# Three attention layers with a feed-forward layer and an expert tail

A Trainium2 kernel in raw Bass, and a series of changes to it. Each change is traced through the code, then its result is given.

A setup stage transposes weights and builds constants; then `layers_stage` runs 48 units, 16 each of self, cross and sigmoid attention, as a software pipeline in which every engine walks the same `ORDER[p]` word list and `LEAD` says which unit a word serves. For each unit, q and k are split into three bf16 parts and copied by DMA into one of four `qstack` and `kstack` slots; TensorE multiplies them into `sT`, ScalarE applies the exponential or sigmoid into one of four `probs` buffers, and TensorE multiplies these by the values into `o_bank`. Projections and transposes pass through two `ring_bank` banks, evacuated under `ring_empty`, and through `copy_bank`, evacuated by ScalarE. Explicit semaphores order all engines; most count finished jobs, so that a wait is a job number plus one, and those of the DMAs rise by 16 per copy. A tail stage adds a last attention and the experts, and stores the result.

## The inputs

The reference program's inputs, by name, type and shape:

~~~text
x: float32 [16, 256, 256]
ctx_768: float32 [16, 120, 192]
L0_attn_in_proj_w: float32 [768, 256]
L0_attn_out_proj_w: float32 [256, 256]
L0_attn_ln_gamma: float32 [256]
L0_attn_ln_beta: float32 [256]
L0_xattn_wq: float32 [256, 256]
L0_xattn_bq: float32 [256]
L0_xattn_wk: float32 [256, 192]
L0_xattn_bk: float32 [256]
L0_xattn_wv: float32 [256, 192]
L0_xattn_bv: float32 [256]
L0_xattn_wo: float32 [256, 256]
L0_xattn_bo: float32 [256]
L0_ffn_kernel: float32 [256, 256]
L0_ffn_bias: float32 [256]
L0_ffn_a: float32 [256, 16]
L0_ffn_b: float32 [16, 256]
L1_attn_q_w: float32 [256, 256]
L1_attn_q_b: float32 [256]
L1_attn_k_w: float32 [256, 256]
L1_attn_k_b: float32 [256]
L1_attn_v_w: float32 [256, 256]
L1_attn_v_b: float32 [256]
L1_attn_o_w: float32 [256, 256]
L1_attn_o_b: float32 [256]
L1_attn_qn_scale: float32 [256]
L1_attn_kn_scale: float32 [256]
L1_xattn_Wq: float32 [256, 256]
L1_xattn_bq: float32 [256]
L1_xattn_Wk: float32 [192, 256]
L1_xattn_bk: float32 [256]
L1_xattn_Wv: float32 [192, 256]
L1_xattn_bv: float32 [256]
L1_ffn_expert_weights: float32 [64, 256, 256]
L1_ffn_hyperplanes: float32 [256, 6]
~~~

## The kernel

This version passes the check below. Parts that the changes do not touch are left out, as marked.

~~~python
from contextlib import ExitStack
import numpy as np
import concourse.bass as bass
from concourse import mybir
ALU = mybir.AluOpType
ACT = mybir.ActivationFunctionType
F32 = mybir.dt.float32
BF16 = mybir.dt.bfloat16
I32 = mybir.dt.int32
AX_X = mybir.AxisListType.X
P = 128
B = 16
S = 256
D = 256
H = 16
HD = D // H
TT = S // P
KT = D // P
SC = 120
C = 192
HH = P // HD
BF_PARTS = 3
PAIRS = [(0, 0), (0, 1), (1, 0), (0, 2), (2, 0), (1, 1)]
STACK = len(PAIRS) * HD
STACK_M = STACK + BF_PARTS
EPS_LN = 1e-5
EPS_RMS = 1e-8
EPS_RENORM = 1e-8
NB = 6
E_COUNT = 64
CHUNKS = B * TT
SLOTS = 4
W_NAMES = ["in_q", "in_k", "in_v", "in_o", "x_q", "x_k", "x_v", "x_o", "l_q", "l_k", "l_v", "l_o"]
# ... lines 34 to 44 left out
class StageSemaphores:
    def __init__(self, nc):
        self.nc, self.held = nc, []
    def __enter__(self):
        return self
    def new(self, name):
        self.held.append(self.nc.alloc_semaphore(name))
        return self.held[-1]
# ... lines 53 to 55 left out
def setup_stage(nc, t, d):
    with ExitStack() as ctx:
        stage_sems = ctx.enter_context(StageSemaphores(nc))
        sem = lambda name: stage_sems.new(name)
        sb = lambda name, shape, dt: ctx.enter_context(nc.sbuf_tensor(name, shape, dt))
# ... lines 61 to 77 left out
        ps = [ctx.enter_context(nc.psum_tensor(f"setup_ps{i}", [P, 2, D], F32)) for i in range(4)]
# ... lines 79 to 104 left out
        def _(sp):
            for j, name in enumerate(W_NAMES):
                src = w_src[name]
                sp.dma_start(raw[:, j, :, 0:src.shape[1]], src.rearrange("(t p) f -> p t f", p=P)).then_inc(w_in, 16)
            for j, name in enumerate(("x_bv", "l_bq", "l_bk", "l_bv")):
                sp.dma_start(rows[0:1, j, :], d[name].rearrange("(a n) -> a n", a=1)).then_inc(small_in, 16)
            for name in ("x_bo", "l_bo", "ffn_bias"):
                sp.dma_start(rows3[name][0:1, :], d[name].rearrange("(a n) -> a n", a=1)).then_inc(small_in, 16)
            with nc.allow_non_contiguous_dma(reason="a vector of 256 spread over partitions"):
                for j, name in enumerate(("ln_gamma", "ln_beta", "qn", "kn")):
                    sp.dma_start(cols[:, j, :], d[name].rearrange("(t p) -> p t", p=P)).then_inc(small_in, 16)
                for name in ("x_bq", "x_bk"):
                    for m in range(KT):
                        sp.dma_start(t["col_" + name][:, m:m + 1],
                                      d[name].rearrange("(m h c) -> m c h", h=HH, c=HD)[m]).then_inc(small_in, 16)
                for name in ("c_bq", "c_bk"):
                    sp.dma_start(t["col_" + name][:, :], d[name].rearrange("(t p) -> p t", p=P)).then_inc(small_in, 16)
            sp.dma_start(ffn_w[:, :, :], d["ffn_w"].rearrange("(t p) f -> p t f", p=P)).then_inc(small_in, 16)
            sp.dma_start(lora_a[:, :, :], d["ffn_a"].rearrange("(t p) f -> p t f", p=P)).then_inc(small_in, 16)
            sp.dma_start(lora_b[:, :], d["ffn_b"]).then_inc(small_in, 16)
            sp.dma_start(t["hyper"][:, :, :], d["hyper"].rearrange("(t p) f -> p t f", p=P)).then_inc(small_in, 16)
            sp.dma_start(t["cos"][:, :], d["cos"]).then_inc(small_in, 16)
            sp.dma_start(t["sin"][:, :], d["sin"]).then_inc(small_in, 16)
            sp.wait_ge(x_in, 64)
            sp.wait_ge(small_in, 16 * 23)
        @block.scalar
        def _(act):
            act.wait_ge(w_in, 16 * len(W_NAMES))
            x_v = d["x"].rearrange("b (t p) f -> p (b t) f", p=P)
            for q in range(4):
                n = CHUNKS // 4
                act.dma_start(t["x"][:, q * n * D:(q + 1) * n * D].rearrange("p (c f) -> p c f", f=D),
                             x_v[:, q * n:(q + 1) * n, :]).then_inc(x_in, 16)
            for j, name in enumerate(W_NAMES):
                if name[-1] in "vo":
                    act.wait_ge(w_ps, j + 1)
                    for k, rows_k in enumerate((P, C - P if name == "x_v" else P)):
                        i = act.activation(t["wT"][0:rows_k, j, k, :], ps[j % 4][0:rows_k, k, :], ACT.Identity)
                    i.then_inc(w_out_act, 1)
        @block.gpsimd
        def _(pool):
            ident, ident_bf = t["ident"], t["ident_bf"]
            pool.memset(ident[:, :], 0.0).then_inc(ident0, 1)
            pool.memset(ident_bf[:, :], 0.0).then_inc(ident0, 1)
            pool.wait_ge(ident0, 2)
            for m in (ident, ident_bf):
                pool.affine_select(out=m[:, :], in_=m[:, :], compare_op=ALU.not_equal, fill=1.0, base=0,
                                   pattern=[[-1, P]], channel_multiplier=1).then_inc(ident_ok, 1)
            constants = [(k[STACK:STACK_M, :], 1.0) for k in t["kstack"]]
            for v in t["v"]:
                constants += [(v[:, :, :, HD + 1:32], 0.0), (v[:, :, :, HD:HD + 1], 1.0)]
            for i, (buf, value) in enumerate(constants):
                pool.wait_ge(ident_ok, 2 + i)
                pool.memset(buf, value).then_inc(ident_ok, 1)
            pool.wait_ge(ident_ok, 2 + len(constants))
            pool.wait_ge(amax_ok, 1)
            pool.partition_all_reduce(amax_all[:, :], amax[:, :], P, bass.bass_isa.ReduceOp.max).then_inc(amax_red, 1)
        @block.vector
        def _(dve):
# ... lines 164 to 216 left out
            dve.tensor_reduce(amax[:, :], ffn_w[:, :, :].rearrange("p t f -> p (t f)"), AX_X, ALU.max,
                              apply_absolute_value=True).then_inc(amax_ok, 1)
            dve.wait_ge(amax_red, 1)
            link(dve.tensor_scalar(step7[:, :], amax_all[:, :], 1.0 / 7.0, None, ALU.mult))
# ... lines 221 to 226 left out
            dve.wait_ge(aT_ps, 1)
            dve.tensor_copy(lora_aT[:, :, :], ps[2][0:HD, 0, :].rearrange("p (k c) -> p k c", k=KT)).then_inc(aT_ok, 1)
            dve.wait_ge(ab_ps, 1)
            dve.tensor_tensor(t["ffn"][:, :, :], quant[:, :, :], ps[3][:, :, :], ALU.add)
        @block.tensor
        def _(pe):
            ident = t["ident"]
            pe.wait_ge(ident_ok, 2)
            for j, name in enumerate(W_NAMES):
                pe.wait_ge(w_in, 16 * len(W_NAMES))
                if j >= 4:
                    pe.wait_ge(w_out if name[-1] in "qk" else w_out_act, (j - 4) // 4 * 2 + j % 2 + 1)
                kk = [(0, P), (1, C - P)] if name in ("x_k", "x_v") else [(0, P), (1, P)]
                for k, rows_k in kk:
                    for e in range(2):
                        i = pe.transpose(ps[j % 4][0:rows_k, k, e * P:(e + 1) * P],
                                         raw[:, j, e, k * P:k * P + rows_k], ident[:, :])
                i.then_inc(w_ps, 1)
            pe.wait_ge(w_out, len(W_NAMES) // 2)
            pe.wait_ge(w_out_act, len(W_NAMES) // 2)
            pe.wait_ge(beta_ok, 1)
            for j in range(2):
                for m in range(KT):
                    for k in range(KT):
                        pe.matmul(ps[2][:, 0, j * KT + m:j * KT + m + 1], t["wT"][:, j, k, m * P:(m + 1) * P],
                                  cols[:, 1, k:k + 1], start=(k == 0), stop=(k == KT - 1))
            for k in range(KT):
                i = pe.matmul(ps[3][:, 0, :], beta_bc[:, k, :], t["wT"][:, 2, k, :], start=(k == 0), stop=(k == KT - 1))
            i.then_inc(bias_ps, 1)
            pe.wait_ge(small_in, 16 * 23)
            pe.wait_ge(ones_ok, 1)
            srcs = [rows[0:1, j, :] for j in range(4)] + [rows3[n][0:1, :] for n in ("x_bo", "l_bo", "ffn_bias")]
            for j, src in enumerate(srcs):
                if j >= 2:
                    pe.wait_ge(bcast_out, j - 1)
                pe.matmul(ps[j % 2][:, 0, :], ones[0:1, :], src, start=True, stop=True).then_inc(bcast_ps, 1)
            pe.wait_ge(bias_out, 1)
            for k in range(KT):
                i = pe.transpose(ps[2][0:HD, 0, k * P:(k + 1) * P], lora_a[:, k, :], ident[:, :])
            i.then_inc(aT_ps, 1)
            pe.wait_ge(aT_ok, 1)
            for k in range(KT):
                i = pe.matmul(ps[3][:, k, :], lora_aT[:, k, :], lora_b[:, :], start=True, stop=True)
            i.then_inc(ab_ps, 1)
KINDS = ("self", "cross", "sigmoid")
UNITS = len(KINDS) * B
FIRST, LAST = -4, UNITS + 1
FFN_LAG = 26
COPY_DMAS = len(PAIRS) * 16
ORDERS = {
    "self": """
        np sT0 s qa s qb p0q dq0 s sT1 s pv2 e0 pv3 o1 e1 s
        ka s kb p0k dk0 oT1 sT2 s e2 p1q dq1 p2q dq2 sT3 e3 nT p1k dk1 s p2k dk2 va rows vb s
        pv0 pv1 o0 s aT s sT4 e4 s z cl s sT5 e5 oT0 xb s
        sT6 e6 pa st fac cx pb s sT7 e7 s""",
    "cross": """
        np sT0 qa qb p0q dq0 sT1 s pv2 e0 pv3 o1 e1 s
        ka kb p0k dk0 oT1 s p1q dq1 nT p1k dk1 s va fr vb p2q dq2 p2k dk2 rows rope_q rope_k
        sT2 e2 aT s sT3 fxb fz pv0 pv1 cx s o0 e3 xb cl
        s pa z st fst fac ffac pb s qT oT0 fa fb kT""",
    "sigmoid": """
        sT0 qa qb rope_q sT1 p0q dq0 pv2 e0 pv3 o1 e1 ka kb rope_k
        sT2 p1q dq1 p0k dk0 fr oT1 e2 sT3 va vb rows p1k dk1 p2q dq2 e3
        pv0 pv1 o0 aT p2k dk2 sT4 fxb st fz e4 sT5 pa z pb e5 xb
        sT6 fst fac ffac qT e6 fa fb sT7 oT0 kT e7""",
}
LEAD = {"sT": 0, "e": 0, "pv": 0, "va": 1, "vb": 1, "nT": 1, "np": 1, "s": 2, "qa": 3, "qb": 3, "ka": 3, "kb": 3, "rope_q": 3,
        "rope_k": 3, "z": 4, "rows": 4, "xb": 4, "cx": 4, "cl": 5, "qT": 3, "kT": 3, "o1": -1, "oT1": -1, "aT": -1,
        "pa": -1, "pb": -1, "st": -2, "fac": -2, "o0": 0, "oT0": 0}
FFN = {"fr": 0, "fxb": 0, "fz": 0, "fa": 0, "fb": 0, "fst": -1, "ffac": -1}
def kind_of(u):
    return KINDS[u // B]
def chunks_of(u):
    return 4 if kind_of(u) == "cross" else 4 * TT
def maxima_of(u):
    return {"self": TT * H * S // 512, "cross": TT * H // 4, "sigmoid": 0}[kind_of(u)]
# ... lines 303 to 306 left out
def jobs_of(p):
    kind = kind_of(min(max(p, 0), UNITS - 1))
    seen, out = {"s": 0}, []
    for word in ORDERS[kind].split():
        job, i = word, 0
        if word[0:2] in ("sT", "pv") or word in ("o0", "o1", "oT0", "oT1") or word[0] == "e":
            job, i = word[:-1], int(word[-1])
        if job in FFN:
# ... lines 315 to 344 left out
PERIODS = range(FIRST, LAST + 1)
ORDER = {p: jobs_of(p) for p in PERIODS}
# ... lines 347 to 349 left out
def layers_stage(nc, t, d):
# ... lines 351 to 364 left out
    with ExitStack() as ctx:
        stage_sems = ctx.enter_context(StageSemaphores(nc))
        sem = lambda name: stage_sems.new("l_" + name)
        sb = lambda name, shape, dt: ctx.enter_context(nc.sbuf_tensor("l_" + name, shape, dt))
# ... lines 369 to 373 left out
        parts = {w: [[sb(f"{w}part{p}{i}", [P, KT * S], BF16) for i in range(BF_PARTS)] for p in range(2)] for w in "qk"}
        probs = [sb(f"probs{i}", [P, 4 * S], F32) for i in range(4)]
        o_sb = [sb(f"o{i}", [P, 2, S], F32) for i in range(2)]
        dsum = sb("dsum", [P, TT, 8], F32)
        rden = [sb(f"rden{i}", [P, TT, 8], F32) for i in range(2)]
        attn = sb("attn", [P, TT, D], F32)
        attnT = sb("attnT", [P, KT, S], F32)
        cx = [sb(f"cx{i}", [SC, C], F32) for i in range(2)]
        cxT = [sb(f"cxT{i}", [P, 2, SC], F32) for i in range(3)]
        tok = {"q": sb("tokq", [P, TT * D], F32), "k": sb("tokk", [P, TT * D], F32)}
        tok_sin = sb("tok_sin", [P, TT * D], F32)
        nmax = [sb(f"nmax{i}", [P, TT, H], F32) for i in range(2)]
        nrest = sb("nrest", [P, TT, H], F32)
        nparts = sb("nparts", [P, TT, BF_PARTS, H], BF16)
        nT = sb("nT", [BF_PARTS * H, S], BF16)
        qstack, kstack, v = t["qstack"], t["kstack"], t["v"]
        sT = [ctx.enter_context(nc.psum_tensor(f"l_sT{i}", [P, 4 * S], F32)) for i in range(2)]
        ring_bank = [ctx.enter_context(nc.psum_tensor(f"l_ring{i}", [P, 512], F32)) for i in range(2)]
        copy_bank = ctx.enter_context(nc.psum_tensor("l_copy", [P, 512], F32))
        o_bank = ctx.enter_context(nc.psum_tensor("l_o", [P, 2, S], F32))
        ring_full, ring_empty = sem("ring_full"), sem("ring_empty")
        copy_full, copy_empty = sem("copy_full"), sem("copy_empty")
        sT_ps, p_ok = sem("sT_ps"), sem("p_ok")
        pv_ps, o_ok = sem("pv_ps"), sem("o_ok")
        rows_ok, xb_ok, stats_ok, factors_ok = sem("rows_ok"), sem("xb_ok"), sem("stats_ok"), sem("factors_ok")
        n_ok, n_dma = sem("n_ok"), sem("n_dma")
        cx_dma = [sem(f"cx_dma{i}") for i in range(2)]
        stack_dma = {w: [sem(f"{w}_dma{i}") for i in range(2)] for w in "qk"}
        first_ok = {w: {False: sem(w + "_first"), True: sem(w + "_first_sig")} for w in "qk"}
        rest_ok = {w: {False: sem(w + "_rest"), True: sem(w + "_rest_sig")} for w in "qk"}
        second_ok = {w: sem(w + "_second") for w in "qk"}
        third_ok = {w: {False: sem(w + "_third"), True: sem(w + "_third_sig")} for w in "qk"}
        tok_ok = {w: sem("tok_" + w) for w in "qk"}
        rot_ok = {w: sem("rot_" + w) for w in "qk"}
        dve_own, pool_own = sem("dve_own"), sem("pool_own")
        block = ctx.enter_context(nc.Block())
        def width(u):
            return SC if kind_of(u) == "cross" else S
        def sig(u):
            return kind_of(u) == "sigmoid"
        def nth(u):
            return u - 2 * B + 1 if sig(u) else u + 1
        def copies_of(u):
            return COPY_DMAS * (u // 2 + 1)
        def last_chunk(u):
            return chunk["sT", u, chunks_of(u) - 1]
        def batch_cols(u):
# ... lines 421 to 425 left out
        W = {"self": 0, "cross": 4, "sigmoid": 8}
        def pv_of(g):
            _, u, c = chunk_list[g]
            return "pv", u, c * 4 // chunks_of(u)
# ... lines 430 to 443 left out
                    factor_counts[kind_of(u), u % B] = total
                elif job == "ffac":
                    total += TT
                    factor_counts["ffn", u] = total
        @block.sync
        def _(sp):
            def load_context(u):
                if u - 2 >= B:
                    sp.wait_ge(copy_full, copied["cx", u - 2, 0] + 1)
                sp.dma_start(cx[u % 2][:, :], d["ctx"][u - B]).then_inc(cx_dma[u % 2], 16)
            def stack_rows(w, part, u):
                if w + str(part) in ("q0", "k0") and u >= SLOTS:
                    sp.wait_ge(sT_ps, last_chunk(u - SLOTS) + 1)
                ready = second_ok[w] if part == 1 else (first_ok if part == 0 else third_ok)[w][sig(u)]
                sp.wait_ge(ready, u + 1 if part == 1 else nth(u))
                stack = (qstack if w == "q" else kstack)[u % SLOTS]
                wd = S if w == "q" else width(u)
                for r, pair in enumerate(PAIRS):
                    if pair["qk".index(w)] == part:
                        dst = stack[r * HD:(r + 1) * HD, 0:H * wd].rearrange("c (h x) -> c h x", h=HH)
                        sp.dma_start(dst, parts[w][u % 2][part][:, 0:KT * wd]).then_inc(stack_dma[w][u % 2], 16)
            for p in PERIODS:
                for job, u, i in ORDER[p]:
                    if job == "cl":
                        load_context(u)
                    elif job[0] == "d":
                        stack_rows(job[1], int(job[2]), u)
        def first_part(eng, w, u):
            wd = KT * (S if w == "q" else width(u))
            eng.wait_ge(copy_empty, copied[(w + "T" if sig(u) else w + "b"), u, 0] + 1)
            if u >= 2:
                eng.wait_ge(stack_dma[w][u % 2], copies_of(u - 2))
            src, first = whole[w][:, 0:wd], parts[w][u % 2][0][:, 0:wd]
            eng.tensor_copy(first, src).then_inc(first_ok[w][sig(u)], 1)
            eng.wait_ge(first_ok[w][sig(u)], nth(u))
            eng.tensor_tensor(src, src, first, ALU.subtract).then_inc(rest_ok[w][sig(u)], 1)
        def third_part(eng, w, u):
            wd = KT * (S if w == "q" else width(u))
            eng.wait_ge(second_ok[w], u + 1)
            p3 = parts[w][u % 2]
            eng.tensor_tensor(p3[2][:, 0:wd], whole[w][:, 0:wd], p3[1][:, 0:wd], ALU.subtract).then_inc(third_ok[w][sig(u)], 1)
        @block.gpsimd
        def _(pool):
# ... lines 487 to 519 left out
            def maximum_parts(u):
                pool.wait_ge(ring_empty, ring["s", u, maxima_of(u) - 1] + 1)
                if u > 0:
                    pool.wait_ge(copy_full, copied["nT", u - 1, 0] + 1)
# ... lines 524 to 537 left out
            for p in PERIODS:
# ... lines 539 to 541 left out
                for job, u, i in ORDER[p]:
                    if job == "np":
                        maximum_parts(u)
                    elif job == "fac":
                        after_unit(u)
                    elif job == "ffac":
                        after_linear(u)
                    elif job in ("p0q", "p0k") and not sig(u):
                        first_part(pool, job[2], u)
                    elif job in ("p2q", "p2k") and not sig(u):
                        third_part(pool, job[2], u)
                    elif job == "xb":
                        add_bias(job, u, t["bc_l_o" if sig(u) else "bc_x_o"])
                    elif job == "fxb":
                        add_bias(job, u, t["bc_ffn"])
                    elif job in ("rope_q", "rope_k"):
                        rotate(job[-1], u)
        @block.scalar
        def _(act):
            def exponentials(u, c):
                g = chunk["sT", u, c]
                act.wait_ge(sT_ps, g + 1)
                if g >= 4:
                    act.wait_ge(pv_ps, pv[pv_of(g - 4)] + 1)
                kp = SC if kind_of(u) == "cross" else P
                act.activation(probs[g % 4][0:kp, :], sT[g % 2][0:kp, :], ACT.Sigmoid if sig(u) else ACT.Exp,
                               scale=HD ** -0.5).then_inc(p_ok, 1)
            def copy_out(job, u):
                act.wait_ge(copy_full, copied[job, u, 0] + 1)
            def transposed_rows(u):
                copy_out("z", u)
                act.activation(zT[u % 3][:, :, :].rearrange("p k s -> p (k s)"), copy_bank[:, :], ACT.Identity).then_inc(copy_empty, 1)
            def transposed_linear_rows(b):
                copy_out("fz", b)
                act.activation(ffn_zT[:, :, :].rearrange("p k s -> p (k s)"), copy_bank[:, :], ACT.Identity).then_inc(copy_empty, 1)
            def transposed_context(u):
                copy_out("cx", u)
                act.activation(cxT[u % 3][:, 0, :], copy_bank[:, 0:SC], ACT.Identity)
                act.activation(cxT[u % 3][0:C - P, 1, :], copy_bank[0:C - P, SC:2 * SC], ACT.Identity).then_inc(copy_empty, 1)
            def projected(w, u):
                copy_out(w + "b", u)
                if u > 0:
                    act.wait_ge(third_ok[w][False], nth(u - 1))
                wd = S if w == "q" else width(u)
                col = t[("col_x_b" if kind_of(u) == "cross" else "col_in_") + w]
                for j in range(KT):
                    i = act.activation(whole[w][:, j * wd:(j + 1) * wd], copy_bank[:, j * wd:(j + 1) * wd], ACT.Identity,
                                       bias=col[:, j:j + 1])
                i.then_inc(copy_empty, 1)
            def rotated(w, u):
                copy_out(w + "T", u)
                act.wait_ge(third_ok[w][sig(u - 1)], nth(u - 1))
                act.activation(whole[w][:, :], copy_bank[:, :], ACT.Identity).then_inc(copy_empty, 1)
            def second_part(w, u):
                act.wait_ge(rest_ok[w][sig(u)], nth(u))
                wd = KT * (S if w == "q" else width(u))
                act.activation(parts[w][u % 2][1][:, 0:wd], whole[w][:, 0:wd], ACT.Identity).then_inc(second_ok[w], 1)
            def maxima_rows(u):
# ... lines 600 to 605 left out
                act.dma_start(dst, nT[:, :]).then_inc(n_dma, 16)
            def outputs(u, half):
                act.wait_ge(pv_ps, pv["pv", u, 2 * half + 1] + 1)
                if u > 0:
                    act.wait_ge(ring_full, ring["oT", u - 1, half] + 1)
                act.activation(o_sb[half][:, :, :], o_bank[:, :, :], ACT.Identity).then_inc(o_ok, 1)
            def attended(u):
                copy_out("aT", u)
                if u > 0:
                    act.wait_ge(ring_full, ring["pb", u - 1, 0] + 1)
                act.activation(attnT[:, :, :].rearrange("p k s -> p (k s)"), copy_bank[:, :], ACT.Identity).then_inc(copy_empty, 1)
            for p in PERIODS:
                for job, u, i in ORDER[p]:
# ... lines 619 to 624 left out
                    elif job == "cx":
                        transposed_context(u)
                    elif job in ("qb", "kb") and not sig(u):
                        projected(job[0], u)
                    elif job in ("qT", "kT"):
# ... lines 630 to 634 left out
                    elif job == "o":
                        outputs(u, i)
                    elif job == "aT":
                        attended(u)
        @block.vector
        def _(dve):
            own = [0]
            def link(i):
                own[0] += 1
                i.then_inc(dve_own, 1)
                dve.wait_ge(dve_own, own[0])
            def bank(job, u, i=0):
                return ring_bank[ring[job, u, i] % 2]
            def filled(job, u, i=0):
                dve.wait_ge(ring_full, ring[job, u, i] + 1)
            def rows(job, u):
                n = rows_no[job, u, 0]
                if job == "fr":
                    dve.wait_ge(factors_ok, factors_after("cross", u))
                    which = 0
                else:
                    dve.wait_ge(factors_ok, factors_after({"self": "start", "cross": "self", "sigmoid": "ffn"}[kind_of(u)], u % B))
                    which = 2 if kind_of(u) == "self" else 0
                if n >= 2:
                    dve.wait_ge(copy_full, copied[z_jobs[n - 2]] + 1)
# ... lines 660 to 665 left out
            def maxima(u, i):
                sk = width(u)
                hb = 512 // sk
                per = H // hb
# ... lines 670 to 673 left out
                dve.tensor_reduce(nmax[u % 2][:, tt, h0:h0 + hb], bank("s", u, i)[:, 0:hb * sk].rearrange("p (h k) -> p h k", h=hb),
                                  AX_X, ALU.max, negate=True).then_inc(ring_empty, 1)
            def values(u):
                filled("vb", u)
# ... lines 678 to 681 left out
                for k in range(kc):
                    src = bank("vb", u)[0:kp, k * D:(k + 1) * D].rearrange("p (h c) -> p h c", c=HD)
                    i = dve.tensor_tensor(v[u % 2][0:kp, k, :, 0:HD], src,
                                          bias[0:kp, :].rearrange("p (h c) -> p h c", c=HD), ALU.add)
                i.then_inc(ring_empty, 1)
            def token_major(w, u):
                filled(w + "b", u)
                if u > 2 * B:
                    dve.wait_ge(copy_full, copied[w + "T", u - 1, 0] + 1)
                for tt in range(TT):
                    c = u % B * TT + tt
                    i = dve.scalar_tensor_tensor(tok[w][:, tt * D:(tt + 1) * D], bank(w + "b", u)[:, tt * D:(tt + 1) * D],
                                                 t["factors"][:, 1, c:c + 1], t["bc_l_" + w][:, :], ALU.mult, ALU.add)
                i.then_inc(ring_empty, 1)
                dve.wait_ge(ring_empty, ring[w + "b", u, 0] + 1)
                dve.sem_inc(tok_ok[w], 1)
            def normalise(u, half):
                filled("oT", u, half)
                heads = bank("oT", u, half)[:, :].rearrange("p (t h c) -> p t h c", t=TT, c=32)
# ... lines 701 to 708 left out
                dve.tensor_tensor(out, heads[:, :, :, 0:HD], rden[half][:, :, :].unsqueeze(3).broadcast_to((P, TT, 8, HD)),
                                  ALU.mult).then_inc(ring_empty, 1)
            def residual(job, u):
                filled(job, u)
# ... lines 713 to 716 left out
                x_u = t["x"][:, seq_of(u)]
                dve.tensor_tensor(x_u, bank(job, u)[:, :], x_u, ALU.add).then_inc(ring_empty, 1)
            def stats(u, after):
                dve.wait_ge(ring_empty, ring[after, u, 0] + 1)
                for tt in range(TT):
                    i = dve.bn_stats(st[:, tt, :], t["x"][:, tile_of(u, tt)])
# ... lines 723 to 726 left out
                i.then_inc(stats_ok, 1)
                dve.wait_ge(stats_ok, stats_no["fst" if after == "fb" else "st", u, 0] + 1)
            for p in PERIODS:
                for job, u, i in ORDER[p]:
# ... lines 731 to 734 left out
                    elif job == "vb":
                        values(u)
                    elif job in ("qb", "kb") and sig(u):
                        token_major(job[0], u)
                    elif job == "oT":
                        normalise(u, i)
                    elif job in ("pb", "fb"):
                        residual(job, u)
                    elif job in ("st", "fst"):
                        stats(u, "fb" if job == "fst" else "pb")
                    elif job in ("p0q", "p0k") and sig(u):
                        first_part(dve, job[2], u)
                    elif job in ("p2q", "p2k") and sig(u):
                        third_part(dve, job[2], u)
        @block.tensor
        def _(pe):
            ident = t["ident"]
            def ring_slot(job, u, i=0):
                n = ring[job, u, i]
                if n >= 2:
                    pe.wait_ge(ring_empty, n - 1)
                return ring_bank[n % 2]
            def copy_slot(job, u):
                n = copied[job, u, 0]
                if n >= 1:
                    pe.wait_ge(copy_empty, n)
                return copy_bank
            def scores(u, c):
                g = chunk["sT", u, c]
                kp = SC if kind_of(u) == "cross" else P
                rows_used = STACK if sig(u) else STACK_M
                if c == 0:
                    for w in "qk":
                        pe.wait_ge(stack_dma[w][u % 2], copies_of(u))
                    if not sig(u):
                        pe.wait_ge(n_dma, 16 * (u + 1))
                if g >= 2:
                    pe.wait_ge(p_ok, g - 1)
                group, kt = c * 4 // chunks_of(u), c % (chunks_of(u) // 4)
                for j in range(4):
                    h = 4 * group + j
                    col = h % HH * KT + h // HH
                    i = pe.matmul(sT[g % 2][0:kp, j * S:(j + 1) * S],
                                  kstack[u % SLOTS][0:rows_used, col * width(u) + kt * kp:col * width(u) + (kt + 1) * kp],
                                  qstack[u % SLOTS][0:rows_used, col * S:(col + 1) * S], start=True, stop=True)
                i.then_inc(sT_ps, 1)
            def times_values(u, group):
                if group == 0:
                    pe.wait_ge(ring_empty, ring["vb", u, 0] + 1)
                if group % 2 == 0 and (u, group) != (0, 0):
                    pe.wait_ge(o_ok, 2 * u + group // 2)
                per = chunks_of(u) // 4
                kp = SC if kind_of(u) == "cross" else P
                for kt in range(per):
                    g = chunk["sT", u, group * per + kt]
                    pe.wait_ge(p_ok, g + 1)
                    for j in range(4):
                        i = pe.matmul(o_bank[32 * j:32 * (j + 1), group % 2, :], v[u % 2][0:kp, kt, 4 * group + j, :],
                                      probs[g % 4][0:kp, j * S:(j + 1) * S], start=(group % 2 == 0 and kt == 0),
                                      stop=(kt == per - 1), skip_group_check=True)
                i.then_inc(pv_ps, 1)
            def row_maxima(u, i):
                if i == 0:
                    for w in "qk":
                        pe.wait_ge(stack_dma[w][u % 2], copies_of(u))
                out = ring_slot("s", u, i)
                sk = width(u)
                hb = 512 // sk
                per = H // hb
                tt, h0 = i // per, i % per * hb
                for j in range(hb):
                    m = pe.matmul(out[:, j * sk:(j + 1) * sk],
                                  qstack[u % SLOTS][0:STACK, (h0 + j) * S + tt * P:(h0 + j) * S + (tt + 1) * P],
                                  kstack[u % SLOTS][0:STACK, (h0 + j) * sk:(h0 + j + 1) * sk], start=True, stop=True)
                m.then_inc(ring_full, 1)
            def transpose_rows(src, out):
# ... lines 811 to 824 left out
            def project_features(w, u, mt):
                cross_k = w == "k" and kind_of(u) == "cross"
                if mt == 0:
                    pe.wait_ge(copy_empty, copied["cx" if cross_k else "z", u, 0] + 1)
                    copy_slot(w + "b", u)
                wd = S if w == "q" else width(u)
                src = cxT[u % 3] if cross_k else zT[u % 3]
                for k in range(KT):
                    kp = (P, C - P)[k] if cross_k else P
                    i = pe.matmul(copy_bank[:, mt * wd:(mt + 1) * wd], t["wT"][0:kp, W[kind_of(u)] + "qk".index(w), k, mt * P:(mt + 1) * P],
                                  src[0:kp, k, 0:wd], start=(k == 0), stop=(k == KT - 1))
                if mt == KT - 1:
                    i.then_inc(copy_full, 1)
            def project_tokens(w, job, u, tt):
                from_context = kind_of(u) == "cross"
                if tt == 0:
                    pe.wait_ge(copy_empty, copied["cx" if from_context else "z", u, 0] + 1)
                    ring_slot(job, u)
                if from_context and tt == 1:
                    return
                out = ring_bank[ring[job, u, 0] % 2]
                kq = SC if from_context else P
                src = cxT[u % 3] if from_context else zT[u % 3]
                for k in range(KT):
                    kp = (P, C - P)[k] if from_context else P
                    i = pe.matmul(out[0:kq, tt * D:(tt + 1) * D], src[0:kp, k, tt * P:tt * P + kq],
                                  t["wT"][0:kp, W[kind_of(u)] + "qkv".index(w), k, :], start=(k == 0), stop=(k == KT - 1))
                if from_context or tt == 1:
                    i.then_inc(ring_full, 1)
            def maxima_transposed(u):
                pe.wait_ge(n_ok, u + 1)
                out = copy_slot("nT", u)
                for tt in range(TT):
                    i = pe.transpose(out[0:BF_PARTS * H, tt * P // 2:(tt + 1) * P // 2].bitcast(BF16),
                                     nparts[:, tt, :, :].rearrange("p a h -> p (a h)"), t["ident_bf"][:, :])
                i.then_inc(copy_full, 1)
            def outputs_transposed(u, half):
                pe.wait_ge(o_ok, 2 * u + half + 1)
                out = ring_slot("oT", u, half)
                for tt in range(TT):
                    for g in range(2):
                        i = pe.transpose(out[:, (tt * 2 + g) * P:(tt * 2 + g + 1) * P], o_sb[half][:, g, tt * P:(tt + 1) * P], ident[:, :])
                i.then_inc(ring_full, 1)
            def attention_transposed(u):
                pe.wait_ge(ring_empty, ring["oT", u, 1] + 1)
                out = copy_slot("aT", u)
                for k in range(KT):
                    for tt in range(TT):
                        i = pe.transpose(out[:, k * S + tt * P:k * S + (tt + 1) * P], attn[:, tt, k * P:(k + 1) * P], ident[:, :])
                i.then_inc(copy_full, 1)
            def project_out(u, tt):
                if tt == 0:
                    pe.wait_ge(copy_empty, copied["aT", u, 0] + 1)
                    ring_slot("pb", u)
                out = ring_bank[ring["pb", u, 0] % 2]
                for k in range(KT):
                    i = pe.matmul(out[:, tt * D:(tt + 1) * D], attnT[:, k, tt * P:(tt + 1) * P], t["wT"][:, W[kind_of(u)] + 3, k, :],
                                  start=(k == 0), stop=(k == KT - 1))
                if tt == TT - 1:
                    i.then_inc(ring_full, 1)
            def linear(b, tt):
                if tt == 0:
                    pe.wait_ge(copy_empty, copied["fz", b, 0] + 1)
                    ring_slot("fb", b)
                out = ring_bank[ring["fb", b, 0] % 2]
                for k in range(KT):
                    i = pe.matmul(out[:, tt * D:(tt + 1) * D], ffn_zT[:, k, tt * P:(tt + 1) * P], t["ffn"][:, k, :],
                                  start=(k == 0), stop=(k == KT - 1))
                if tt == TT - 1:
                    i.then_inc(ring_full, 1)
            for p in PERIODS:
                for job, u, i in ORDER[p]:
                    if job == "sT":
                        scores(u, i)
                    elif job == "pv":
                        times_values(u, i)
                    elif job == "s":
# ... lines 902 to 904 left out
                    elif job == "cx":
                        context(u)
                    elif job in ("qa", "qb", "ka", "kb") and not sig(u):
                        project_features(job[0], u, "ab".index(job[1]))
                    elif job in ("qa", "qb", "ka", "kb"):
                        project_tokens(job[0], job[0] + "b", u, "ab".index(job[1]))
                    elif job in ("va", "vb"):
# ... lines 912 to 925 left out
TAIL_ORDER = "cl fac s q rows2 hash choose z y pT k z2 v rows cx mean add out"
TAIL_LEAD = {"s": 0, "pT": 0, "out": 0, "q": 1, "k": 1, "v": 1, "z": 2, "rows": 3, "cx": 2, "cl": 3, "fac": -1, "add": -5, "y": -6}
TAIL_PERIODS = range(-3, B + 6)
# ... lines 929 to 941 left out
def tail_stage(nc, t, d):
    SCALE = D ** -0.5
    GROUP = 2
    PER = GROUP * TT
    ROWS, EXPERTS = 5, 2 * PER
# ... lines 947 to 949 left out
    with ExitStack() as ctx:
        stage_sems = ctx.enter_context(StageSemaphores(nc))
        sem = lambda name: stage_sems.new("t_" + name)
        sb = lambda name, shape, dt: ctx.enter_context(nc.sbuf_tensor("t_" + name, shape, dt))
        ps = lambda name: ctx.enter_context(nc.psum_tensor("t_" + name, [P, 512], F32))
# ... lines 955 to 1009 left out
        def _(sp):
            def load_context(b):
                if b >= 2:
                    sp.wait_ge(ctx_ps, ctx_no("cx", b - 2) + 1)
                sp.dma_start(cx[b % 2][:, :], d["ctx"][b]).then_inc(cx_dma[b % 2], 16)
            def load_experts(g):
                sp.wait_ge(picked_ok, g + 1)
                row = picked_row[0:1, g * 2 * PER:(g + 1) * 2 * PER]
                sp.dma_start(row, picked[:, :]).then_inc(picked_dma, 16)
                sp.wait_ge(picked_dma, 16 * (g + 1))
                for c in range(g * PER, (g + 1) * PER):
                    if c >= EXPERTS:
                        sp.wait_ge(both_ok, c - EXPERTS + 1)
                    load_expert(sp, c, 0)
                    if g < B // GROUP - 1:
                        load_expert(sp, c, 1)
            def store_rows(b):
                sp.wait_ge(y_ok, b + 1)
                sp.dma_start(d["out"][b].rearrange("(t p) f -> p t f", p=P),
                             t["x"][:, b * TT * D:(b + 1) * TT * D].rearrange("p (t f) -> p t f", t=TT)).then_inc(store, 16)
            for name in ("c_wq", "c_wk", "c_wv"):
                sp.dma_start(w[name][:, 0, :], d[name][0:P, :]).then_inc(w_dma, 16)
                rest = d[name].shape[0] - P
                sp.dma_start(w[name][0:rest, 1, :], d[name][P:P + rest, :]).then_inc(w_dma, 16)
            sp.dma_start(bc_v[:, :], d["c_bv"].rearrange("(a n) -> a n", a=1).broadcast_to((P, D))).then_inc(w_dma, 16)
            for p in TAIL_PERIODS:
                for job, b in tail_jobs(p):
                    if job == "cl":
                        load_context(b)
                    elif job == "y":
                        store_rows(b)
                    elif job == "choose":
                        load_experts(b)
            sp.wait_ge(store, 16 * B)
        @block.gpsimd
        def _(pool):
            own = [0]
            def link(i):
                own[0] += 1
                i.then_inc(pool_own, 1)
                pool.wait_ge(pool_own, own[0])
            def factors(b):
                pool.wait_ge(stats_ok, b + 1)
                f = t["factors"][:, :, b * TT:(b + 1) * TT]
                var = t["mv"][:, 2 * b * TT:2 * (b + 1) * TT].rearrange("p (c two) -> p c two", two=2)[:, :, 1]
                link(pool.tensor_scalar(f[:, 3], var, EPS_LN, None, ALU.add))
                pool.tensor_tensor(f[:, 0], f[:, 3], t["minus_half"][:, b * TT:(b + 1) * TT], ALU.pow).then_inc(factors_ok, 1)
            def add_pair(c):
                pool.wait_ge(expert_dma[c % EXPERTS], 32 * (c // EXPERTS + 1))
                if c >= PER:
                    pool.wait_ge(y_ps, (c - PER) // TT + 1)
                pair = experts[c % EXPERTS]
                pool.tensor_tensor(both[c % PER][:, :, :], pair[:, 0], pair[:, 1], ALU.add).then_inc(both_ok, 1)
            for p in TAIL_PERIODS:
                for job, b in tail_jobs(p):
                    if job == "fac":
                        factors(b)
                    elif job == "add":
                        for tt in range(TT):
                            add_pair(b * TT + tt)
        @block.scalar
        def _(act):
            def exponentials(b):
                act.wait_ge(max_ok, b + 1)
                if b > 0:
                    act.wait_ge(pT_ps, b)
                if b > 1:
                    act.wait_ge(res_ok, b - 1)
                for tt in range(TT):
                    i = act.activation(probs[:, tt, :], s_bank[:, tt * SC:(tt + 1) * SC], ACT.Exp, bias=nbias[b % 2][:, tt:tt + 1],
                                       scale=SCALE, accum_out=sums[b % 2][:, tt:tt + 1])
                i.then_inc(exp_ok, 1)
# ... lines 1082 to 1102 left out
            def rows(b):
                act.wait_ge(rows_ps, rows_no("z", b) + 1)
                if b > 1:
                    act.wait_ge(q_ps, b - 1)
                act.activation(zT[b % 2][:, :, :].rearrange("p k s -> p (k s)"), rows_bank[:, :], ACT.Identity).then_inc(rows_out, 1)
# ... lines 1108 to 1143 left out
        def _(dve):
# ... lines 1145 to 1161 left out
            def rows(b):
                if b > 0:
                    dve.wait_ge(rows_ps, rows_no("z", b - 1) + 1)
                normalise(z, b).then_inc(rows_ok, 1)
# ... lines 1166 to 1198 left out
            W = lambda j: work[:, j, :]
# ... lines 1200 to 1356 left out
def decoder_kernel(nc, d):
    with ExitStack() as ctx:
        def sb(name, shape, dt, scope=ctx):
            return scope.enter_context(nc.sbuf_tensor(name, shape, dt))
# ... lines 1361 to 1381 left out
_INS = {
# ... lines 1383 to 1394 left out
def kernel(**inputs):
# ... lines 1396 to 1403 left out
    d = {key[3:]: nc.dram_tensor(key, a.shape, _mybir.dt.from_np(a.dtype), kind="ExternalInput").ap()
         for key, a in arrays.items()}
    d["out"] = nc.dram_tensor("out_y", (B, S, D), _mybir.dt.float32, kind="ExternalOutput").ap()
# ... lines 1407 to 1410 left out
~~~

## The check

Each version is built for the chip and then run in the instruction-level simulator with its race detector on. The run must end, and the outputs must be finite and agree with the reference within bounds. A version can fail by a data race (a PSUM bank conflict among them), a semaphore race, a deadlock, NaN or inf, wrong values, a read of memory that it has not written, or a refusal by the build. The simulator fills memory that was never written with NaN and refuses most reads of bytes that still belong to an earlier tile.

## Change 1, to the kernel above

~~~diff
--- before.py
+++ after.py
@@ -787,7 +787,7 @@
                 kp = SC if kind_of(u) == "cross" else P
                 for kt in range(per):
                     g = chunk["sT", u, group * per + kt]
-                    pe.wait_ge(p_ok, g + 1)
+                    pe.wait_ge(p_ok, 2 * g + 2)
                     for j in range(4):
                         i = pe.matmul(o_bank[32 * j:32 * (j + 1), group % 2, :], v[u % 2][0:kp, kt, 4 * group + j, :],
                                       probs[g % 4][0:kp, j * S:(j + 1) * S], start=(group % 2 == 0 and kt == 0),
~~~

The change makes `times_values` wait for `p_ok` to reach `2 * g + 2` instead of `g + 1` before it multiplies chunk `g`. Two things are to be checked: whether that count ensures that `probs[g % 4]` holds chunk `g` when the matmuls read it, and whether `exponentials` can raise `p_ok` that far without work that comes later on the queue of `times_values`.

`exponentials` adds one to `p_ok` per chunk, and the Trainium skill's PSUM page calls ScalarE's queue strict FIFO, so a count of g + 1 already means that chunk g is in `probs[g % 4]`. The awaited 2g + 2 is never smaller. Chunk g + 4 overwrites that buffer only after `pv_ps` counts the group that read chunk g. The data are therefore right whenever the matmuls run.

In period 0 the words run `e0`, `e1`, `e2`, `e3`, then `pv0 pv1 o0 s aT s sT4 e4`. Four exponentials bring `p_ok` to 4. `pv0` takes chunks 0 and 1, asks for 2 and 4, and brings `pv_ps` to 1.

`pv1` starts with g = 2 and asks for 6, which needs the exponentials of chunks 4 and 5. Their scores, `sT4` and `sT5`, are queued on TensorE behind `pv1`. ScalarE stops even earlier, at `o0`: `act.wait_ge(pv_ps, pv["pv", u, 2 * half + 1] + 1)` asks for 2, which `pv1` itself must add. `p_ok` stays at 4 and `pv_ps` at 1, so the kernel deadlocks.

Verdict: it deadlocks.

Result: the version deadlocked.

~~~text
DeadlockException: Deadlock detected!
simulate(): machine quiescent with 50 timeline(s) still parked — deadlock:
  core 0 I-1530: parked on SemWait { wait: SyncWait { sync_type: semaphore, id: 101, ant_name: Some("l_ring_empty"), wait_mode: sem_ge_imm, wait_value: Some(51), wait_reg: None }, receive_overhead_ns: 8 }
  core 0 I-3081: parked on SemWait { wait: SyncWait { sync_type: semaphore, id: 106, ant_name: Some("l_pv_ps"), wait_mode: sem_ge_imm, wait_value: Some(2), wait_reg: None }, receive_overhead_ns: 8 }
  core 0 I-3083: parked on DeviceAcquire { device: Engine { engine: Activation, component: WAIT_STAGE }, role: OTHER, parts: DeviceParts { mask: 65535, mode: 0 } }
[cut]
~~~

## Change 2, to the kernel above

~~~diff
--- before.py
+++ after.py
@@ -275,7 +275,7 @@
 COPY_DMAS = len(PAIRS) * 16
 ORDERS = {
     "self": """
-        np sT0 s qa s qb p0q dq0 s sT1 s pv2 e0 pv3 o1 e1 s
+        np sT0 s qa s qb p0q dq0 s pv2 pv3 sT1 s e0 o1 e1 s
         ka s kb p0k dk0 oT1 sT2 s e2 p1q dq1 p2q dq2 sT3 e3 nT p1k dk1 s p2k dk2 va rows vb s
         pv0 pv1 o0 s aT s sT4 e4 s z cl s sT5 e5 oT0 xb s
         sT6 e6 pa st fac cx pb s sT7 e7 s""",
~~~

The change moves `pv2` and `pv3` in the "self" order ahead of `sT1`, leaving `e0`, `o1` and `e1` after it. Two things are to be checked: whether the `p_ok` counts that `times_values` awaits at the new position come from exponentials that need no later matmul, and whether `outputs` has emptied `o_bank` before `pv2` starts writing it.

`o1` has `LEAD` -1 and awaits group 3 of its unit, so the `pv2` and `pv3` ahead of it in period p serve unit p - 1. They multiply chunks 8p - 4 to 8p - 1, and their largest `p_ok` count is 8p. The `e0` now behind them would make 8p + 1, which they do not ask for. Count 8p comes from `e7` of the preceding period; that awaits `sT7` and, for chunk 8p - 5, `pv1`. Both are queued on TensorE in the preceding period. In turn `e0` and `e1` await, besides their own scores, `pv2`, which still precedes them.

For `o_bank`, `pe.wait_ge(o_ok, 2 * u + group // 2)` at `pv2` asks for 2p - 1. `outputs(p - 1, 0)` adds that count on completing its read, at `o0` in the preceding period. `pv3` writes the other 256 columns with `start` false, and `o1` reads only after it. The next `pv0` awaits 2p, the end of that read. Neither move creates a missing order or a circle.

Verdict: it passes the check.

Result: the version passed the check.

## Change 3, to the kernel above

~~~diff
--- before.py
+++ after.py
@@ -387,8 +387,8 @@
         nparts = sb("nparts", [P, TT, BF_PARTS, H], BF16)
         nT = sb("nT", [BF_PARTS * H, S], BF16)
         qstack, kstack, v = t["qstack"], t["kstack"], t["v"]
-        sT = [ctx.enter_context(nc.psum_tensor(f"l_sT{i}", [P, 4 * S], F32)) for i in range(2)]
-        ring_bank = [ctx.enter_context(nc.psum_tensor(f"l_ring{i}", [P, 512], F32)) for i in range(2)]
+        sT = [ctx.enter_context(nc.psum_tensor(f"l_sT{i}", [P, 2 * S], F32)) for i in range(3)]
+        ring_bank = [ctx.enter_context(nc.psum_tensor(f"l_ring{i}", [P, 512], F32)) for i in range(3)]
         copy_bank = ctx.enter_context(nc.psum_tensor("l_copy", [P, 512], F32))
         o_bank = ctx.enter_context(nc.psum_tensor("l_o", [P, 2, S], F32))
         ring_full, ring_empty = sem("ring_full"), sem("ring_empty")
@@ -453,7 +453,7 @@
                 sp.dma_start(cx[u % 2][:, :], d["ctx"][u - B]).then_inc(cx_dma[u % 2], 16)
             def stack_rows(w, part, u):
                 if w + str(part) in ("q0", "k0") and u >= SLOTS:
-                    sp.wait_ge(sT_ps, last_chunk(u - SLOTS) + 1)
+                    sp.wait_ge(sT_ps, 2 * last_chunk(u - SLOTS) + 2)
                 ready = second_ok[w] if part == 1 else (first_ok if part == 0 else third_ok)[w][sig(u)]
                 sp.wait_ge(ready, u + 1 if part == 1 else nth(u))
                 stack = (qstack if w == "q" else kstack)[u % SLOTS]
@@ -560,12 +560,14 @@
         def _(act):
             def exponentials(u, c):
                 g = chunk["sT", u, c]
-                act.wait_ge(sT_ps, g + 1)
                 if g >= 4:
                     act.wait_ge(pv_ps, pv[pv_of(g - 4)] + 1)
                 kp = SC if kind_of(u) == "cross" else P
-                act.activation(probs[g % 4][0:kp, :], sT[g % 2][0:kp, :], ACT.Sigmoid if sig(u) else ACT.Exp,
-                               scale=HD ** -0.5).then_inc(p_ok, 1)
+                for half in range(2):
+                    n = 2 * g + half
+                    act.wait_ge(sT_ps, n + 1)
+                    act.activation(probs[g % 4][0:kp, half * 2 * S:(half + 1) * 2 * S], sT[n % 3][0:kp, :],
+                                   ACT.Sigmoid if sig(u) else ACT.Exp, scale=HD ** -0.5).then_inc(p_ok, 1)
             def copy_out(job, u):
                 act.wait_ge(copy_full, copied[job, u, 0] + 1)
             def transposed_rows(u):
@@ -644,7 +646,7 @@
                 i.then_inc(dve_own, 1)
                 dve.wait_ge(dve_own, own[0])
             def bank(job, u, i=0):
-                return ring_bank[ring[job, u, i] % 2]
+                return ring_bank[ring[job, u, i] % 3]
             def filled(job, u, i=0):
                 dve.wait_ge(ring_full, ring[job, u, i] + 1)
             def rows(job, u):
@@ -751,9 +753,9 @@
             ident = t["ident"]
             def ring_slot(job, u, i=0):
                 n = ring[job, u, i]
-                if n >= 2:
-                    pe.wait_ge(ring_empty, n - 1)
-                return ring_bank[n % 2]
+                if n >= 3:
+                    pe.wait_ge(ring_empty, n - 2)
+                return ring_bank[n % 3]
             def copy_slot(job, u):
                 n = copied[job, u, 0]
                 if n >= 1:
@@ -768,16 +770,18 @@
                         pe.wait_ge(stack_dma[w][u % 2], copies_of(u))
                     if not sig(u):
                         pe.wait_ge(n_dma, 16 * (u + 1))
-                if g >= 2:
-                    pe.wait_ge(p_ok, g - 1)
                 group, kt = c * 4 // chunks_of(u), c % (chunks_of(u) // 4)
-                for j in range(4):
-                    h = 4 * group + j
-                    col = h % HH * KT + h // HH
-                    i = pe.matmul(sT[g % 2][0:kp, j * S:(j + 1) * S],
-                                  kstack[u % SLOTS][0:rows_used, col * width(u) + kt * kp:col * width(u) + (kt + 1) * kp],
-                                  qstack[u % SLOTS][0:rows_used, col * S:(col + 1) * S], start=True, stop=True)
-                i.then_inc(sT_ps, 1)
+                for half in range(2):
+                    n = 2 * g + half
+                    if n >= 3:
+                        pe.wait_ge(p_ok, n - 2)
+                    for j in range(2):
+                        h = 4 * group + 2 * half + j
+                        col = h % HH * KT + h // HH
+                        i = pe.matmul(sT[n % 3][0:kp, j * S:(j + 1) * S],
+                                      kstack[u % SLOTS][0:rows_used, col * width(u) + kt * kp:col * width(u) + (kt + 1) * kp],
+                                      qstack[u % SLOTS][0:rows_used, col * S:(col + 1) * S], start=True, stop=True)
+                    i.then_inc(sT_ps, 1)
             def times_values(u, group):
                 if group == 0:
                     pe.wait_ge(ring_empty, ring["vb", u, 0] + 1)
@@ -787,7 +791,7 @@
                 kp = SC if kind_of(u) == "cross" else P
                 for kt in range(per):
                     g = chunk["sT", u, group * per + kt]
-                    pe.wait_ge(p_ok, g + 1)
+                    pe.wait_ge(p_ok, 2 * g + 2)
                     for j in range(4):
                         i = pe.matmul(o_bank[32 * j:32 * (j + 1), group % 2, :], v[u % 2][0:kp, kt, 4 * group + j, :],
                                       probs[g % 4][0:kp, j * S:(j + 1) * S], start=(group % 2 == 0 and kt == 0),
@@ -842,7 +846,7 @@
                     ring_slot(job, u)
                 if from_context and tt == 1:
                     return
-                out = ring_bank[ring[job, u, 0] % 2]
+                out = ring_bank[ring[job, u, 0] % 3]
                 kq = SC if from_context else P
                 src = cxT[u % 3] if from_context else zT[u % 3]
                 for k in range(KT):
@@ -876,7 +880,7 @@
                 if tt == 0:
                     pe.wait_ge(copy_empty, copied["aT", u, 0] + 1)
                     ring_slot("pb", u)
-                out = ring_bank[ring["pb", u, 0] % 2]
+                out = ring_bank[ring["pb", u, 0] % 3]
                 for k in range(KT):
                     i = pe.matmul(out[:, tt * D:(tt + 1) * D], attnT[:, k, tt * P:(tt + 1) * P], t["wT"][:, W[kind_of(u)] + 3, k, :],
                                   start=(k == 0), stop=(k == KT - 1))
@@ -886,7 +890,7 @@
                 if tt == 0:
                     pe.wait_ge(copy_empty, copied["fz", b, 0] + 1)
                     ring_slot("fb", b)
-                out = ring_bank[ring["fb", b, 0] % 2]
+                out = ring_bank[ring["fb", b, 0] % 3]
                 for k in range(KT):
                     i = pe.matmul(out[:, tt * D:(tt + 1) * D], ffn_zT[:, k, tt * P:(tt + 1) * P], t["ffn"][:, k, :],
                                   start=(k == 0), stop=(k == KT - 1))
~~~

The change splits each score chunk into two halves that rotate over three one-bank `sT` buffers, widens `ring_bank` to three banks, and rescales the waits. Two things are to be checked: whether every writer and reader of `sT` and `ring_bank` agrees on buffer and count, and whether each `p_ok` count awaited in `scores` is reachable through `exponentials` without a `times_values` queued after it.

The three `sT` tensors, three `ring_bank` tensors, `copy_bank` and `o_bank` take 3 + 3 + 1 + 1 = 8 banks. `scores` writes half n into `sT[n % 3]` after `p_ok` reaches n - 2, when half n - 3 has been read; `exponentials` reads it after `sT_ps` reaches n + 1. `ring_slot` awaits `ring_empty` at n - 2, and `bank`, `project_tokens`, `project_out` and `linear` all index `% 3`. `2 * g + 2` and `2 * last_chunk(u - SLOTS) + 2` count both halves. The buffers and counts agree.

Unit 0's eight chunks bring `p_ok` to 16. In period 1, `sT1` is chunk 9, halves 18 and 19. Half 18 asks for 16 and runs. Half 19 asks for 17, the first half of chunk 8, which is unit 1's `e0`. Before its loop, `act.wait_ge(pv_ps, pv[pv_of(g - 4)] + 1)` needs chunk 4's group, `pv2` of unit 0, so it asks for 3; `pv0` and `pv1` gave 2. The words read `sT1 s pv2 e0`, so TensorE holds `pv2` behind `sT1`. TensorE awaits ScalarE, ScalarE awaits that `pv2`, and the kernel deadlocks.

Verdict: it deadlocks.

Result: the version deadlocked.

~~~text
DeadlockException: Deadlock detected!
simulate(): machine quiescent with 20 timeline(s) still parked — deadlock:
  core 0 I-1544: parked on SemWait { wait: SyncWait { sync_type: semaphore, id: 103, ant_name: Some("l_copy_empty"), wait_mode: sem_ge_imm, wait_value: Some(17), wait_reg: None }, receive_overhead_ns: 8 }
  core 0 I-3117: parked on SemWait { wait: SyncWait { sync_type: semaphore, id: 106, ant_name: Some("l_pv_ps"), wait_mode: sem_ge_imm, wait_value: Some(3), wait_reg: None }, receive_overhead_ns: 4 }
  core 0 I-516: parked on SemWait { wait: SyncWait { sync_type: semaphore, id: 122, ant_name: Some("l_k_first"), wait_mode: sem_ge_imm, wait_value: Some(5), wait_reg: None }, receive_overhead_ns: 0 }
[cut]
~~~
